# A change to a kernel

A Trainium2 kernel in raw Bass. Each change is traced through the code before it is run; then its result is given, and at the end why.

## The inputs

From the reference program:

~~~python
kernel_name = 'mk_adaln_d1_jaxref_r8_f4a0f6'
~~~

The reference program's inputs, by name, type and shape:

~~~text
L0_attn_x: float32 [2, 1024, 256]
L0_attn_Wq: float32 [256, 2048]
L0_attn_bq: float32 [2048]
L0_attn_Wk: float32 [256, 2048]
L0_attn_bk: float32 [2048]
L0_attn_Wv: float32 [256, 2048]
L0_attn_bv: float32 [2048]
L0_attn_Wo: float32 [2048, 256]
L0_attn_bo: float32 [256]
L0_ffn_wq_gate: int32 [704, 256]
L0_ffn_s_gate: float32 [704]
L0_ffn_wq_up: int32 [704, 256]
L0_ffn_s_up: float32 [704]
L0_ffn_wq_down: int32 [256, 704]
L0_ffn_s_down: float32 [256]
L0_c: float32 [2, 256]
L0_wmod: float32 [256, 1536]
~~~

## The kernel

This version passes the check below. Parts that the changes do not touch are left out, as marked.

~~~python
from contextlib import ExitStack
import numpy as np
import concourse.bass as bass
from concourse import mybir
F32 = mybir.dt.float32
F32R = mybir.dt.float32r
BF16 = mybir.dt.bfloat16
I32 = mybir.dt.int32
ALU = mybir.AluOpType
ACT = mybir.ActivationFunctionType
AX = mybir.AxisListType.X
P = 128
BATCH, SEQ, DIM = 2, 1024, 256
# ... lines 14 to 18 left out
NQ = SEQ // P
NTT = TOK // P
CH = 512
NCH = TOK // CH
HM = (HID + P - 1) // P
HLAST = HID - (HM - 1) * P
FULL = HM - 1
PAIRS = HEADS // 2
UNITS = 2 * BATCH
TILES = UNITS * NQ
SQUARE = 32
EPS = 1e-5
SCALE = DH ** -0.5
WHOLE = 256.0
ZERO_POINT = 128.0
MASKED = -3.0e38
COL_BQ, COL_BK, COL_BV = 0, HEADS, 2 * HEADS
COL_C = 3 * HEADS
COL_SG = COL_C + BATCH * KT
COL_SU = COL_SG + HM
COL_SD = COL_SU + HM
NCOLS = COL_SD + KT
SROWS = NCOLS - COL_SG
MOD_SA, MOD_CA, MOD_SB, MOD_CB, MOD_GA, MOD_GB = (KT * j for j in range(6))
LATE_PAIRS = [(which, p) for p in range(HM // 2) for which in range(2)]
DOWN_PAIRS = HM // 2
GU = 8
GU_F32 = 4
NORMAL_AT = {6: 2}
EARLY_NORMAL_AT = {9: 3}
TURN_AT = {7: (4,), 8: (5,), 13: (6,), 14: (7,)}
LOW_AT = {0: (2,), 1: (3,), 8: (4, 5), 14: (6,), 15: (7,)}
PAUSE_AT = {1: 1}
OUT_TILES = [(2 * n, 2) for n in range(NTT // 2 - 2)] + [(n, 1) for n in range(NTT - 4, NTT)]
ORDER = [0, 7, 1, 6, 2, 5, 3, 4]
P_AT = [0, 1, 9, 11, 0, 3, 9, 13]
P_BLOCKS = 18
ALL_UNITS = PAIRS * UNITS
SIDE = (7, 6)
SIDE_STEPS = [s for s in range(NQ) if ORDER[s] in SIDE]
N_SIDE = len(SIDE)
SIDE_SLOT = {7: 0, 6: 1, 5: 0}
SIDE_DMAS = (P // SQUARE) ** 2
def has_side(u, step):
    return step in SIDE_STEPS and u != ALL_UNITS - 1
T_GROUPS = [0 if s in SIDE_STEPS else (t + 4) // 4 for s, t in enumerate(ORDER)]
T_UNIT = sum(T_GROUPS)
def first_group(u, step):
    here = T_GROUPS if u != ALL_UNITS - 1 else [(t + 4) // 4 for t in ORDER]
    return sum(here[:step])
T_TOTAL = (ALL_UNITS - 1) * T_UNIT + first_group(ALL_UNITS - 1, NQ)
WQ, WK, WV, WO = range(4)
TENSOR_PLAN = """make:K0+ make:Q0+ scores:0 turn:6.0- turn:7.0- scores:1 scores:2 turn:7.1- make:P0- turn:0.0
        make:P1- scores:3 make:W00- make:K1+ scores:4 make:W01- turn:2.0 make:Q1+
        make:W10- scores:5 make:W11- make:V0 turn:4.0 scores:6 make:V1 turn:5.0 scores:7
        turn:5.1"""
SCALAR_PLAN = """out:K0+ exp:7- turn:6.0- exp:0 split:V out:Q0+ turn:7.0- turn:7.1- high:P0- turn:0.0 exp:1 exp:2
        high:P1- high:K0+ high:Q0+ exp:3 out:K1+ split:K side:1 turn:2.0 exp:4 out:Q1+
        split:Q exp:5 turn:4.0 high:V0 high:K1+ high:V1 turn:5.0 exp:6 split:O side:3 turn:5.1 high:Q1+"""
VECTOR_PLAN = """max:0 turn:6.0- turn:7.0- turn:7.1- max:1 low:P0- add:K0+ max:2 side:1 turn:0.0 add:Q0+ low:P1- max:3
        sum:W00- max:4 sum:W01- turn:2.0 sum:W10- side:3 max:5 sum:W11- add:K1+
        turn:4.0 max:6 low:V0 add:Q1+ low:V1 max:7 turn:5.0 turn:5.1"""
POOL_PLAN = """rotate:K0+ split:V rotate:Q0+ low:K0+ low:Q0+ side:1 rotate:K1+ split:K rotate:Q1+ split:Q low:K1+ side:3 low:Q1+
        split:O"""
SYNC_PLAN = """swap:K0+ swap:Q0+ side:1 swap:K1+ swap:Q1+ side:3"""
PLANS_0 = {
    TENSOR_PLAN: """make:P0- make:P1- mods:1 scores:0 xn:4 make:K0+ xn:5 scores:1 make:Q0+ xn:6 xn:7 scores:2 scores:3
        make:B0 turn:0.0 make:B1 scores:4 make:K1+ turn:2.0 scores:5 make:Q1+ make:V0
        turn:4.0 scores:6 make:V1 turn:5.0 scores:7 turn:5.1""",
    SCALAR_PLAN: """exp:0 out:K0+ xout:4 xout:5 exp:1 out:Q0+ xout:6 xout:7 exp:2 turn:0.0 exp:3 high:K0+ high:Q0+
        side:1 exp:4 out:K1+ turn:2.0 out:Q1+ exp:5 turn:4.0 high:V0 high:V1 high:K1+ turn:5.0 exp:6 split:O side:3 turn:5.1 high:Q1+""",
    VECTOR_PLAN: """max:0 max:1 xlow:4 xlow:5 max:2 side:1 max:3 add:K0+ xlow:6 xlow:7 turn:0.0 sum:B0 add:Q0+ sum:B1
        max:4 gates:0 turn:2.0 side:3 max:5
        turn:4.0 max:6 low:V0 add:K1+ low:V1 max:7 turn:5.0 add:Q1+ turn:5.1""",
    POOL_PLAN: """rotate:K0+ rotate:Q0+ low:K0+ low:Q0+ side:1 rotate:K1+ rotate:Q1+ low:K1+ side:3 low:Q1+ bias:0 split:O"""}
PLANS_30 = {
    TENSOR_PLAN: """make:K0+ make:Q0+ scores:0 turn:6.0- turn:7.0- scores:1 scores:2 turn:7.1- make:P0- turn:0.0
        make:P1- scores:3 make:W00- make:K1+ scores:4 make:W01- turn:2.0 make:Q1+
        make:W10- scores:5 make:W11- make:L0 make:L1 turn:4.0 scores:6 make:L2 make:L3 turn:5.0 scores:7
        make:L4 turn:5.1 make:L5""",
    SCALAR_PLAN: """out:K0+ exp:7- turn:6.0- exp:0 out:Q0+ turn:7.0- turn:7.1- float:3 high:P0- turn:0.0 exp:1 exp:2
        high:P1- high:K0+ high:Q0+ exp:3 out:K1+ side:1 turn:2.0 exp:4 out:Q1+
        exp:5 out:L0 turn:4.0 out:L1 high:K1+ out:L2 turn:5.0 out:L3 exp:6 side:3 turn:5.1 out:L4 high:Q1+ out:L5""",
    VECTOR_PLAN: """largest:0 max:0 turn:6.0- turn:7.0- turn:7.1- max:1 low:P0- add:K0+ max:2 side:1 turn:0.0 add:Q0+ largest:1
# ... lines 103 to 174 left out
class Span:
# ... lines 176 to 191 left out
    def tiles(self, u, step):
        return self.count(u * NQ + step, TILES)
    def passes(self, n):
        return self.count(n, 1)
    def groups(self, u, step, more=0):
        return self.count(u * T_UNIT + first_group(u, step) + more, UNITS * T_UNIT)
    def sides(self, u, step, more=0):
# ... lines 199 to 203 left out
def build(nc, x, wq, bq, wk, bk, wv, bv, wo, bo, wq_gate, s_gate, wq_up, s_up, wq_down, s_down, c, wmod,
          cos, sin, out):
    with ExitStack() as ctx:
        def sem(name):
            return ctx.enter_context(nc.semaphore(name))
        base = (nc.sbuf_base + 31) // 32 * 32
        KB = 1024
        A_HTH, A_HTL, A_Y = 0, 16 * KB, 32 * KB
        A_QK, A_V, A_PT = 48 * KB, 80 * KB, 112 * KB
        A_W, A_ROPE, A_RAW, A_P, A_SMALL = 148 * KB, 172 * KB, 188 * KB, 194 * KB, 194 * KB + 512 * P_BLOCKS
        A_WO, A_O = A_W + 12 * KB, A_W + 16 * KB
        A_SIDE = nc.sbuf_usable_end // 32 * 32 - base - 12 * KB
        small_at = [A_SMALL]
        def at(name, offset, shape, dt):
            return nc.alloc_sbuf_tensor_at(name, shape, dt, offset=base + offset)
        def small(name, shape, dt):
            size = int(np.prod(shape[1:])) * (2 if dt == BF16 else 4)
            t = at(name, small_at[0], shape, dt)
            small_at[0] += (size + 31) // 32 * 32
            return t
        hT_hi = at("hT_hi", A_HTH, [P, KT, TOK], F32R)
        hT_lo = at("hT_lo", A_HTL, [P, KT, TOK], F32R)
        y = at("y", A_Y, [P, NTT, DIM], F32)
        qk_hi = at("qk_hi", A_QK, [P, 2, 2, SEQ], F32R)
        qk_lo = at("qk_lo", A_QK + 16 * KB, [P, 2, 2, SEQ], F32R)
        v_hi = at("v_hi", A_V, [P, BATCH, NQ, 2 * DH], F32R)
        v_lo = at("v_lo", A_V + 16 * KB, [P, BATCH, NQ, 2 * DH], F32R)
        pT_hi = at("pT_hi", A_PT, [P, NQ + 1, CH], F32R)
        pT_lo = at("pT_lo", A_PT + 18 * KB, [P, NQ + 1, CH], F32R)
        w_hi = at("w_hi", A_W, [P, 3, KT, 2 * DH], F32R)
        w_lo = at("w_lo", A_W + 6 * KB, [P, 3, KT, 2 * DH], F32R)
        wo_hi = at("wo_hi", A_WO, [P, 2, DIM], F32R)
        wo_lo = at("wo_lo", A_WO + 2 * KB, [P, 2, DIM], F32R)
        o_hi = at("o_hi", A_O, [P, 2, CH], F32R)
        o_lo = at("o_lo", A_O + 4 * KB, [P, 2, CH], F32R)
        cos_sb = at("cos_sb", A_ROPE, [P, SEQ], F32)
        sin_sb = at("sin_sb", A_ROPE + 4 * KB, [P, SEQ], F32)
        straight = at("straight", A_ROPE + 8 * KB, [P, 2, CH], F32)
        swapped = at("swapped", A_ROPE + 12 * KB, [P, 2, CH], F32)
# ... lines 243 to 250 stand in the diff
        bq_s = small("bq_s", [P, HEADS], F32)
        tanh_c = small("tanh_c", [P, BATCH * KT], F32)
        silu_c = small("silu_c", [P, BATCH * KT], F32)
        mod = small("mod", [P, 6 * KT, BATCH], F32)
        sign = small("sign", [P, 2 * KT, BATCH], F32)
        magnitude = small("magnitude", [P, 2 * KT, BATCH], F32)
        bn = small("bn", [P, NTT, 6], F32)
        mv = small("mv", [P, NTT, 2], F32)
        var = small("var", [P, NTT], F32)
        root = small("root", [P, NTT], F32)
        rstd = small("rstd", [P, NTT], F32)
        newton = small("newton", [P, NTT], F32)
        neg_max = small("neg_max", [P, NQ], F32)
        row_sum = small("row_sum", [P, 2, NQ], F32)
        inv_sum = small("inv_sum", [P, 2, NQ], F32)
        assert small_at[0] <= A_SIDE, (small_at[0], A_SIDE)
        x_in = at("x_in", A_QK, [P, NTT, DIM], F32)
        wmod_a = at("wmod_a", A_QK + 24 * KB, [P, KT, 4, DIM], F32)
        xn = at("xn", A_PT, [P, NTT, DIM], F32)
        h32 = at("h32", A_PT + 28 * KB, [P, 4, CH], F32)
        wmod_g = at("wmod_g", A_V + 8 * KB, [P, KT, 2, DIM], F32)
        wo_all = at("wo_all", A_Y, [P, HEADS, DIM], F32)
        straight_b = at("straight_b", A_V + 24 * KB, [P, 2, CH], F32)
        swapped_b = at("swapped_b", A_V + 28 * KB, [P, 2, CH], F32)
        b_rows = at("b_rows", A_P, [3 * HEADS, P], F32)
        c_rows = at("c_rows", A_P + 512, [BATCH * KT, P], F32)
        s_rows = at("s_rows", A_O + 1024, [SROWS, P], F32)
        bo_wide = at("bo_wide", A_O, [P, DIM], F32)
        x2 = at("x2", A_QK, [P, NTT, DIM], F32)
        int_main = [at("int_gate", A_HTH, [P, 4, DIM], I32), at("int_up", A_HTH + 8 * KB, [P, 4, DIM], I32)]
        f_main = [at("f_gate", A_HTH, [P, 4, DIM], F32), at("f_up", A_HTH + 8 * KB, [P, 4, DIM], F32)]
        int_rest = at("int_rest", A_HTL, [P, 2, HM - 4, DIM], I32)
        f_rest = at("f_rest", A_HTL, [P, 2, HM - 4, DIM], F32)
        int_down = at("int_down", A_RAW, [P, KT, HM * P], I32)
        f_down = at("f_down", A_RAW, [P, KT, HM * P], F32)
        wg_hi = at("wg_hi", A_ROPE, [P, KT, 2 * HID], F32R)
        wg_full = [at("gate_full", A_V, [P, KT, HM * P], F32), at("up_full", A_V + 16 * KB, [P, KT, FULL * P], F32)]
# ... lines 288 to 296 left out
        wd_full = at("wd_full", A_QK + 16 * KB, [P, HM, DIM], F32)
        h2_32 = [at("h2_32a", A_HTH + 4 * KB, [P, 2, CH], F32), at("h2_32b", A_HTH + 12 * KB, [P, 2, CH], F32),
                 at("h2_32c", A_V + 8 * KB, [P, 2, CH], F32), at("h2_32d", A_V + 12 * KB, [P, 2, CH], F32)]
        g_row = [at("ga_row", A_V + 22 * KB, [P, BATCH, DIM], F32), at("gb_row", A_QK + 22 * KB, [P, BATCH, DIM], F32)]
        xn2 = [at("xn2_0", A_HTL + 4 * KB, [P, 4, DIM], F32), at("xn2_1", A_HTL + 12 * KB, [P, 4, DIM], F32),
               at("xn2_2", A_V + 24 * KB, [P, 4, DIM], F32), at("xn2_3", A_V + 28 * KB, [P, 4, DIM], F32)]
        gu = [at("gu_a", A_ROPE + 11 * KB, [P, 2, CH], F32), at("gu_b", A_PT + 32 * KB, [P, 2, CH], F32)]
        gu_hi = at("gu_hi", A_PT, [P, GU, CH], F32R)
        gu_lo = at("gu_lo", A_PT + 2 * KB * GU, [P, GU, CH], F32R)
        gated = at("gated", A_ROPE + 11 * KB, [P, DIM], F32)
        silu_g = at("silu_g", A_P + 4 * KB, [P, 2, CH], F32)
# ... lines 308 to 314 left out
        assert small_at[0] <= A_SIDE, (small_at[0], A_SIDE)
        ps_s = ctx.enter_context(nc.psum_tensor("ps_s", [P, 2, SEQ], F32))
        ps_t = ctx.enter_context(nc.psum_tensor("ps_t", [P, 2, CH], F32))
        ps_r = ctx.enter_context(nc.psum_tensor("ps_r", [P, 2, CH], F32))
# ... lines 319 to 356 left out
        squares_ready = sem("squares_ready")
        side_landed = {t: sem(f"side_landed{t}") for t in SIDE}
        side_hi_ready = {t: sem(f"side_hi_ready{t}") for t in SIDE}
        side_ready = {t: sem(f"side_ready{t}") for t in SIDE}
# ... lines 361 to 428 left out
        def turned_at(t, k0, k1):
            if t < 4:
                return lambda pT: pT.rearrange("p s q -> p (s q)")[:, t * P:t * P + (t + 1) * 3 * P]\
                    .rearrange("p (k q) -> p k q", q=3 * P)[:, :, 0:P]
            return lambda pT: pT[:, 9 - k1:9 - k0, (t - 4) * P:(t - 4) * P + P]
# ... lines 434 to 450 left out
        def _(sp):
            def load_w(j, n):
# ... lines 453 to 456 left out
                sp.dma_start(w_buffers[j][0], src).then_inc(raw_ready[j], 16)
            def load_x(n):
                sp.dma_start(x_in[:, 4 * n:4 * n + 4, :], x_t[:, 4 * n:4 * n + 4, :]).then_inc(x_ready[n], 16)
            def load_mod(j, part, done):
                sp.dma_start(wmod_a[:, :, j, :], wmod_t[:, :, part, :]).then_inc(done, 16)
            sp.dma_start(c_rows[:, :], c.rearrange("b (k p) -> (b k) p", p=P)).then_inc(c_ready, 16)
            load_x(0)
            load_x(1)
            load_mod(0, 0, wmod_a_ready)
            load_mod(1, 1, wmod_a_ready)
            for n, src in enumerate((bq, bk, bv)):
                sp.dma_start(b_rows[n * HEADS:n * HEADS + HEADS, :], src.rearrange("(h d) -> h d", d=DH))\
                    .then_inc(b_rows_ready, 16)
            load_w(WK, 0)
            load_w(WQ, 0)
            load_x(2)
            load_x(3)
            sp.dma_start(cos_sb[:, :], cos).then_inc(tables_ready, 16)
            sp.dma_start(sin_sb[:, :], sin).then_inc(tables_ready, 16)
            load_w(WV, 0)
            load_mod(2, 3, wmod_b_ready)
            load_mod(3, 4, wmod_b_ready)
            for j, part in enumerate((2, 5)):
                sp.dma_start(wmod_g[:, :, j, :], wmod_t[:, :, part, :]).then_inc(wmod_b_ready, 16)
            sp.wait_ge(zeroed, 1)
            for src, r0 in ((s_gate, 0), (s_up, HM)):
                sp.dma_start(s_rows[r0:r0 + HM - 1, :], src[0:(HM - 1) * P].rearrange("(m p) -> m p", p=P))\
                    .then_inc(s_rows_ready, 16)
                sp.dma_start(s_rows[r0 + HM - 1:r0 + HM, 0:HLAST],
                             src[(HM - 1) * P:HID].rearrange("(a p) -> a p", a=1)).then_inc(s_rows_ready, 16)
            sp.dma_start(s_rows[2 * HM:SROWS, :], s_down.rearrange("(k p) -> k p", p=P)).then_inc(s_rows_ready, 16)
            def swap_halves(ps, piece):
                q = RANK[piece] % 2
                src, dst = rope_buffers(piece)
                sp.wait_ge(straight_ready, ps.rank(piece, 1))
                half = DH // 2
                for a, b in ((0, half), (half, 0)):
                    sp.dma_start(dst[a:a + half, q, :], src[b:b + half, q, :])\
                        .then_inc(first_swapped[RANK[piece]] if piece in FIRST_QK else swapped_ready[q], 16)
            def move_squares(ps, u, step):
# ... lines 497 to 506 stand in the diff
                    for what, _, piece in unit_plan(SYNC_PLAN, u):
                        if what == "swap":
                            swap_halves(ps, piece)
                        else:
                            move_squares(ps, u, *piece)
                    if n < PAIRS and u % UNITS == 1:
                        for j, shared in ((WK, WK), (WQ, WQ), (WV, WO)):
                            sp.wait_ge(w_ready[shared], ps.passes(n))
                            load_w(j, ps.passes(n))
                    if n < PAIRS and u % UNITS == 2:
                        sp.wait_ge(w_ready[WV], ps.passes(n + 1))
                        load_w(WO, ps.passes(n))
            for piece in FIRST_QK:
                swap_halves(Span(0, 0), piece)
            sp.dma_start(bo_wide[:, :], bo.rearrange("(a n) -> a n", a=1).broadcast_to([P, DIM]))\
                .then_inc(wo_all_ready, 16)
            sp.dma_start(wo_all[:, :, :], wo_t).then_inc(wo_all_ready, 16)
            sp.wait_ge(w_ready[WV], 1)
            load_w(WO, 0)
            run(Span(0, 1))
            with sp.Fori(0, LAST) as i:
                run(Span(1, 1 + UNITS, i))
            sp.wait_ge(piece_made, PIECE_AT[("qk", ALL_UNITS - 3, 0, 1)] + 1)
            for n, src in enumerate((wq_gate, wq_up)):
                sp.dma_start(int_main[n][:, :, :], src[0:4 * P, :].rearrange("(m p) d -> p m d", p=P))\
                    .then_inc(ints_ready[n], 16)
                sp.dma_start(int_rest[:, n, 0, :], src[4 * P:5 * P, :]).then_inc(ints_ready[2], 16)
                sp.dma_start(int_rest[0:HLAST, n, 1, :], src[5 * P:HID, :]).then_inc(ints_ready[2], 16)
            run(Span(ALL_UNITS - 3, ALL_UNITS - 2))
            for j in range(4):
                sp.wait_ge(w_ready[j], PAIRS)
            down_src = wq_down.rearrange("(k p) h -> p k h", p=P)
            sp.dma_start(int_down[:, :, 0:HID], down_src).then_inc(ints_ready[3], 16)
            sp.dma_start(int_down[:, :, HID:HM * P], down_src[:, :, FULL * P:HID]).then_inc(ints_ready[3], 16)
            run(Span(ALL_UNITS - 2, ALL_UNITS - 1))
            def load_x2(n):
                sp.dma_start(x2[:, 4 * n:4 * n + 4, :], x_t[:, 4 * n:4 * n + 4, :]).then_inc(x2_in_ready[n], 16)
            sp.wait_ge(scores_ready, (ALL_UNITS - 1) * NQ)
            load_x2(0)
            load_x2(1)
            sp.wait_ge(scores_ready, ALL_UNITS * NQ)
            load_x2(2)
            load_x2(3)
            for first, size in OUT_TILES:
                sp.wait_ge(out_ready, first + size)
                sp.dma_start(out_t[:, first:first + size, :], y[:, first:first + size, :]).then_inc(stored, 16)
            sp.wait_ge(stored, 16 * len(OUT_TILES))
        @block.gpsimd
        def _(pool):
            pool.memset(s_rows[:, :], 0.0).then_inc(zeroed, 1)
            pool.memset(largest[:, :], 0.0).then_inc(largest_cleared, 1)
            pool.memset(ident[:, :], 0.0).then_inc(pool_chain, 1)
            pool.memset(mask_wide[:, :], 0.0).then_inc(pool_chain, 1)
            pool.wait_ge(pool_chain, 2)
            pool.affine_select(out=ident[:, :], in_=ident[:, :], compare_op=ALU.not_equal, fill=1.0, base=0,
                               pattern=[[-1, P]], channel_multiplier=1).then_inc(consts_ready, 1)
            pool.affine_select(out=mask_wide[:, SEQ - P:SEQ], in_=mask_wide[:, SEQ - P:SEQ], compare_op=ALU.is_ge,
                               fill=MASKED, base=0, pattern=[[-1, P]], channel_multiplier=1).then_inc(mask_ready, 1)
            def w_low(j, n):
                raw, hi, lo = w_buffers[j]
                pool.wait_ge(w_hi_ready[j], n + 1)
                pool.tensor_tensor(lo, raw, hi.bitcast(F32), ALU.subtract).then_inc(w_ready[j], 1)
            def rotate(ps, piece):
                q, chunk = RANK[piece] % 2, piece[3]
                pool.wait_ge(swapped_ready[q], ps.count((RANK[piece] - 4) // 2 * 32 + 32, PER_PASS["qk"] // 2 * 32))
                cs = slice(chunk * CH, chunk * CH + CH)
                pool.tensor_tensor(swapped[:, q, :], swapped[:, q, :], sin_sb[:, cs], ALU.mult)
                pool.tensor_tensor(straight[:, q, :], straight[:, q, :], cos_sb[:, cs], ALU.mult).then_inc(rotated, 1)
            def qk_low(ps, piece):
                _, unit, which, chunk = piece
                if piece == ("qk", 1, 1, 0):
                    pool.wait_ge(mod_ready, 2)
                pool.wait_ge(qk_hi_ready, ps.rank(piece, 1))
                hi, lo = qk_at(unit % 2, which, chunk * CH, CH)
                pool.tensor_tensor(lo, rope_buffers(piece)[0][:, RANK[piece] % 2, :], hi.bitcast(F32), ALU.subtract)\
                    .then_inc(qk_ready, 1)
            def side_low(ps, u, step):
                t = ORDER[step]
# ... lines 585 to 592 stand in the diff
            pool.wait_ge(tables_ready, 32)
            for n, piece in enumerate(FIRST_QK):
                buf = rope_buffers(piece)[1][:, n % 2, :]
                pool.wait_ge(first_swapped[n], 32)
                pool.tensor_tensor(buf, buf, sin_sb[:, piece[3] * CH:piece[3] * CH + CH], ALU.mult).then_inc(rotated, 1)
            def run(ps):
                for what, x, piece in ps.work(POOL_PLAN):
                    if what == "rotate":
                        rotate(ps, piece)
                    elif what == "low":
                        qk_low(ps, piece)
                    elif what == "side":
                        side_low(ps, x, *piece)
                    elif what == "bias":
                        pool.wait_ge(attn_bias_ready, 2)
                        pool.tensor_copy(y[:, 1:NTT, :], y[:, 0, None, :].broadcast_to([P, NTT - 1, DIM])).then_inc(y_added, 1)
                    else:
                        w_low(x, ps.passes(piece))
            run(Span(0, 1))
            with pool.Fori(0, LAST) as i:
                run(Span(1, 1 + UNITS, i))
            run(Span(1 + LAST * UNITS, ALL_UNITS + 1))
            def gate_rows(n):
                part = (slice(None), slice(4 * n, 4 * n + 4), slice(None))
                pool.tensor_tensor(y[part], y[part], g_row[0][:, n // 2, None, :].broadcast_to([P, 4, DIM]), ALU.mult)\
                    .then_inc(pool_chain, 1)
            def add_rows(n, chain):
                part = (slice(None), slice(4 * n, 4 * n + 4), slice(None))
                pool.wait_ge(x2_in_ready[n], 16)
                pool.wait_ge(pool_chain, chain)
                pool.tensor_tensor(x2[part], x2[part], y[part], ALU.add).then_inc(x2_ready, 1)
            def gate_wo():
                hi, lo = wo_hi[:, 1, :], wo_lo[:, 1, :]
                pool.wait_ge(piece_made, PIECE_AT[("wo", ALL_UNITS - 3, 1, 1)] + 1)
                pool.tensor_tensor(gated[:, :], hi.bitcast(F32), lo.bitcast(F32), ALU.add).then_inc(pool_chain, 1)
                pool.wait_ge(pool_chain, 5)
                pool.tensor_tensor(gated[:, :], gated[:, :], g_row[0][:, 1, :], ALU.mult).then_inc(gated_ready, 1)
            def gate_wo_low():
                pool.wait_ge(gated_hi_ready, 1)
                pool.tensor_tensor(wo_lo[:, 1, :], gated[:, :], wo_hi[:, 1, :].bitcast(F32), ALU.subtract).then_inc(wo_gated, 1)
# ... lines 633 to 648 left out
            def h2_low(n):
                pool.wait_ge(h2_hi_ready, n + 1)
                part = (slice(None), n % KT, slice(n // KT * CH, n // KT * CH + CH))
                pool.tensor_tensor(hT_lo[part], h2_at(n), hT_hi[part].bitcast(F32), ALU.subtract).then_inc(h2_ready, 1)
# ... lines 653 to 666 left out
            for n in range(NCH * HM - 2):
# ... lines 668 to 677 left out
                pool.tensor_tensor(low, gu_at(n, size), gu_hi[0:size, n % GU, :].bitcast(F32), ALU.subtract)\
# ... lines 679 to 682 left out
        def _(act):
            def w_high(j):
                raw, hi, _ = w_buffers[j]
                nc.scalar.activation(hi, raw, ACT.Copy).then_inc(w_hi_ready[j], 1)
# ... lines 687 to 697 left out
            def gate_out(ps, piece):
                act.wait_ge(piece_made, ps.pieces(piece))
                nc.scalar.activation(g_row[piece[1]][:, :, :],
                                     ps_r[:, ps.bank(piece), :].rearrange("p (b n) -> p b n", b=BATCH), ACT.Copy)\
                    .then_inc(g_ready, 1)
            def qk_high(ps, piece):
# ... lines 704 to 706 left out
                nc.scalar.activation(hi, rope_buffers(piece)[0][:, RANK[piece] % 2, :], ACT.Copy).then_inc(qk_hi_ready, 1)
            def v_high(ps, piece):
                _, pb, j = piece
                act.wait_ge(piece_made, ps.pieces(piece))
                nc.scalar.activation(v_hi[:, pb % BATCH, 2 * j:2 * j + 2, :],
                                     ps_r[:, ps.bank(piece), :].rearrange("p (t n) -> p t n", t=2),
                                     ACT.Copy).then_inc(v_hi_ready, 1)
            def o_high(ps, piece):
                act.wait_ge(piece_made, ps.pieces(piece))
                nc.scalar.activation(o_hi[:, piece[2], :], ps_r[:, ps.bank(piece), :], ACT.Copy).then_inc(o_hi_ready, 1)
            def col_out(first, size, n, src):
                act.wait_ge(cols_turned, n)
                nc.scalar.activation(cols[:, first:first + size], src[:, 0:size], ACT.Copy).then_inc(cols_ready, 1)
            def mod_out(n, src):
                first, last = ((MOD_SA, MOD_SB), (MOD_SB, MOD_GB + KT))[n]
                nc.scalar.activation(mod[:, first:last, :], src[:, 0:(last - first) * BATCH].rearrange("p (j b) -> p j b", b=BATCH),
                                     ACT.Copy).then_inc(mod_ready, 1)
# ... lines 724 to 753 left out
                w_high(j)
            act.wait_ge(gain_ready, 1)
            for n in range(GROUPS4 // 2):
                h_out(n)
            act.wait_ge(bq_ready, 1)
            act.wait_ge(raw_ready[WV], 16)
            w_high(WV)
            first = Span(0, 0)
            for n, piece in enumerate(FIRST_QK):
                qk_out(first, piece)
                if n == 1:
                    roots(2, slice(NTT // 2, NTT))
            for piece in FIRST_V:
                v_high(first, piece)
            whiten(8)
            whiten(9)
            qk_high(first, FIRST_QK[0])
            whiten(10)
            whiten(11)
            qk_high(first, FIRST_QK[1])
            v_high(first, ("v", 0, 2))
            whiten(12)
            whiten(13)
            qk_high(first, FIRST_QK[2])
            v_high(first, ("v", 0, 3))
            qk_high(first, FIRST_QK[3])
            late_mods_out()
            whiten(14)
            whiten(15)
            def turn_out(ps, u, step, j):
                k0, k1 = groups_of(ORDER[step])[j]
                act.wait_ge(turned, ps.groups(u, step, j + 1))
                nc.scalar.activation(
                    turned_at(ORDER[step], k0, k1)(pT_hi),
                    ps_t[:, (first_group(u, step) + j) % 2, 0:(k1 - k0) * P].rearrange("p (k q) -> p k q", q=P),
                    ACT.Copy).then_inc(pT_hi_ready, 1)
            def side_high(ps, u, step):
                t = ORDER[step]
# ... lines 792 to 798 stand in the diff
                act.wait_ge(max_ready, ps.tiles(u, step + 1))
                if u * NQ + step > 3:
                    act.wait_ge(turned, ps.groups(*divmod(u * NQ + step - 2, NQ)))
                    if has_side(*divmod(u * NQ + step - 3, NQ)):
                        act.wait_ge(squares_ready, ps.sides(*divmod(u * NQ + step - 3, NQ), 1))
                nc.scalar.activation(halved(t, probs[:, P_AT[step] * P:(P_AT[step] + t + 1) * P]), score_rows(step, t),
                                     ACT.Exp, bias=neg_max[:, t:t + 1], scale=-1.0,
                                     accum_out=row_sum[:, u % 2, t:t + 1]).then_inc(exp_ready, 1)
            def to_float(which):
                act.wait_ge(ints_ready[which], (16, 16, 64, 32)[which])
                if which < 2:
                    ins = nc.scalar.activation(f_main[which][:, :, :], int_main[which][:, :, :], ACT.Copy, bias=-ZERO_POINT)
                elif which == 2:
                    nc.scalar.activation(f_rest[:, :, 0, :], int_rest[:, :, 0, :], ACT.Copy, bias=-ZERO_POINT)
                    ins = nc.scalar.activation(f_rest[0:HLAST, :, 1, :], int_rest[0:HLAST, :, 1, :], ACT.Copy, bias=-ZERO_POINT)
                else:
                    ins = nc.scalar.activation(f_down[:, :, :], int_down[:, :, :], ACT.Copy, bias=-ZERO_POINT)
                ins.then_inc(wf_ready[which], 1)
            def late_out(ps, piece):
                which, first, size = late_span(piece[1])
                act.wait_ge(piece_made, ps.pieces(piece))
                src = ps_r[:, ps.bank(piece), 0:KT * size].rearrange("p (k h) -> p k h", k=KT)
                for full, _, h0, h1 in late_parts(which, first, size):
                    ins = nc.scalar.activation(full, src[:, :, h0:h1], ACT.Copy)
                ins.then_inc(late_full, 1)
            def down_out(ps, piece):
                n, bank = piece[1], ps.bank(piece)
                act.wait_ge(piece_made, ps.pieces(piece))
                nc.scalar.activation(wd_full[:, 2 * n:2 * n + 2, :],
                                     ps_r[:, bank, :].rearrange("p (m d) -> p m d", m=2), ACT.Copy).then_inc(down_full, 1)
            def normal(t):
                act.wait_ge(rstd2_ready, t // 8 + 1)
                nc.scalar.activation(xn2[t // 4][:, t % 4, :], x2[:, t, :], ACT.Identity, bias=shift_x2[:, t:t + 1],
                                     scale=rstd[:, t:t + 1]).then_inc(xn2_ready, 1)
            def h2_parts(n, src):
                k, b = n % KT, n // KT // 2
                shift, gain = mod[:, MOD_SB + k, b:b + 1], mod[:, MOD_CB + k, b:b + 1]
                nc.scalar.activation(h2_at(n), src, ACT.Identity, bias=shift, scale=gain)
# ... lines 837 to 852 left out
            def gu_high(n):
# ... lines 854 to 858 left out
                nc.scalar.activation(gu_hi[0:size, n % GU, :], gu_at(n, size), ACT.Copy).then_inc(gu_hi_ready, 1)
# ... lines 860 to 866 left out
            def do(ps, what, x, piece):
# ... lines 868 to 889 left out
                elif what == "gated":
                    act.wait_ge(gated_ready, 1)
                    nc.scalar.activation(wo_hi[:, 1, :], gated[:, :], ACT.Copy).then_inc(gated_hi_ready, 1)
# ... lines 893 to 916 left out
        def _(dve):
# ... lines 918 to 923 left out
            def norm(src, dst, tiles, tile_ready, done):
                moments(src, tiles, tile_ready)
                reciprocal_roots(tiles)
                normalise(src, dst, tiles, done)
# ... lines 928 to 949 left out
            def normalise(src, dst, tiles, done):
                for t in tiles:
                    ins = nc.vector.tensor_scalar(dst(t), src[:, t, :], mv[:, t, 0:1], rstd[:, t:t + 1],
                                                  ALU.subtract, ALU.mult)
# ... lines 954 to 966 left out
            def h_low(n):
                dve.wait_ge(hhi_ready, n + 1)
                part = (slice(None), n % KT, slice(n // KT * CH, n // KT * CH + CH))
                nc.vector.tensor_tensor(hT_lo[part], h32[:, n % 4, :], hT_hi[part].bitcast(F32), ALU.subtract)\
# ... lines 971 to 987 left out
            def v_low(ps, piece):
# ... lines 989 to 991 left out
                nc.vector.tensor_tensor(v_lo[part], ps_r[:, ps.bank(piece), :].rearrange("p (t n) -> p t n", t=2),
                                        v_hi[part].bitcast(F32), ALU.subtract).then_inc(v_ready, 1)
            def o_low(ps, piece):
                chunk = piece[2]
                dve.wait_ge(o_hi_ready, ps.rank(piece, 1))
                nc.vector.tensor_tensor(o_lo[:, chunk, :], ps_r[:, ps.bank(piece), :], o_hi[:, chunk, :].bitcast(F32),
                                        ALU.subtract).then_inc(o_ready, 1)
# ... lines 999 to 1002 left out
            def first_low(n):
# ... lines 1004 to 1006 left out
                nc.vector.tensor_tensor(lo, rope_buffers(FIRST_QK[n])[0][:, n % 2, :], hi.bitcast(F32), ALU.subtract)\
# ... lines 1008 to 1025 left out
            first_low(3)
            dve.wait_ge(mask_ready, 1)
            def bias_row(ps, piece):
                dve.wait_ge(piece_made, ps.pieces(piece))
                dve.wait_ge(wo_all_ready, 32)
                more = bo_wide[:, :]
                if piece[1] == 1:
                    dve.wait_ge(attn_bias_ready, 1)
                    more = y[:, 0, :]
                nc.vector.tensor_tensor(y[:, 0, :], ps_r[:, ps.bank(piece), 0:DIM], more, ALU.add)\
                    .then_inc(attn_bias_ready, 1)
            def gate_columns():
                gains(1)
                dve.wait_ge(cols_ready, 3)
                gates, scaled = mod[:, MOD_GA:MOD_GB + KT, :], mod[:, MOD_GB:MOD_GB + KT, :]
                nc.vector.tensor_scalar(sign[:, :, :], gates, 0.0, 2.0, ALU.is_ge, ALU.mult)
                link(nc.vector.scalar_tensor_tensor(magnitude[:, :, :], gates, -1.0, gates, ALU.mult, ALU.max))
                link(nc.vector.tensor_scalar(magnitude[:, :, :], magnitude[:, :, :], 0.25, None, ALU.max))
                link(nc.vector.scalar_tensor_tensor(gates, sign[:, :, :], -1.0, magnitude[:, :, :], ALU.add, ALU.mult))
                nc.vector.tensor_tensor(scaled, scaled, cols[:, COL_SD:COL_SD + KT, None].broadcast_to([P, KT, BATCH]),
                                        ALU.mult).then_inc(gates_ready, 1)
            def turn_low(ps, u, step, j):
                t = ORDER[step]
                k0, k1 = groups_of(t)[j]
                if u * T_UNIT + first_group(u, step) + j == 1:
                    dve.wait_ge(hT_ready, GROUPS4)
                dve.wait_ge(pT_hi_ready, ps.groups(u, step, j + 1))
                nc.vector.tensor_tensor(
                    turned_at(t, k0, k1)(pT_lo),
                    ps_t[:, (first_group(u, step) + j) % 2, 0:(k1 - k0) * P].rearrange("p (k q) -> p k q", q=P),
                    turned_at(t, k0, k1)(pT_hi).bitcast(F32), ALU.subtract).then_inc(pT_ready, 1)
            def side_squares(ps, u, step):
                t = ORDER[step]
                dve.wait_ge(exp_ready, ps.tiles(u, step + 1))
                v, before = (u, SIDE_STEPS[SIDE_STEPS.index(step) - 1]) if step != SIDE_STEPS[0] else (u - 1, SIDE_STEPS[-1])
                if v >= 0:
                    dve.wait_ge(side_landed[ORDER[before]], ps.units_done(v, 16 * SIDE_DMAS))
                for w, other in ((u, 7), (u - 1, 5), (u - 1, t)) if t == 5 else ((u - 1, 5), (u - 1, t)):
# ... lines 1064 to 1071 stand in the diff
                    dve.wait_ge(y_added, 1)
                if j == 0:
                    nc.vector.reciprocal(inv_sum[:, u % 2, 4 * chunk:4 * chunk + 4],
                                         row_sum[:, u % 2, 4 * chunk:4 * chunk + 4]).then_inc(inv_ready, 1)
                    dve.wait_ge(inv_ready, ps.count(RANK[piece] // 2 + 1, PER_PASS["wo"] // 2))
                dve.wait_ge(piece_made, ps.pieces(piece))
                total = y
                if u == ALL_UNITS - 1:
                    dve.wait_ge(x2_ready, 3 + chunk)
                    total = x2
                for s in range(2):
                    t = 4 * chunk + 2 * j + s
                    tt = unit_batch(u) * NQ + t
                    ins = nc.vector.scalar_tensor_tensor(
                        total[:, tt, :], ps_r[:, ps.bank(piece), s * DIM:s * DIM + DIM], inv_sum[:, u % 2, t:t + 1],
                        total[:, tt, :], ALU.mult, ALU.add)
                ins.then_inc(y_added, 1)
            def x2_moments(n):
                tiles = range(4 * n, 4 * n + 4)
                if n < 2:
                    dve.wait_ge(x2_ready, n + 1)
                else:
                    dve.wait_ge(y_added, 1 + 4 * (ALL_UNITS - 1) + 2 * (n - 1))
                for t in tiles:
                    last = nc.vector.bn_stats(bn[:, t, :], x2[:, t, :])
                link(last)
                for t in tiles:
                    last = nc.vector.bn_aggr(mv[:, t, :], bn[:, t, :])
                link(last)
                part = slice(tiles[0], tiles[-1] + 1)
                link(nc.vector.tensor_scalar(var[:, part], mv[:, part, 1], EPS, None, ALU.add))
            def x2_roots(n):
                part = slice(4 * n, 4 * n + 8)
                root_of = guess[:, part].bitcast(F32)
                link(nc.vector.tensor_scalar(guess[:, part], var[:, part].bitcast(I32), 1, None, ALU.arith_shift_right))
                link(nc.vector.tensor_scalar(guess[:, part], guess[:, part], -1.0, float(0x5f3759df), ALU.mult, ALU.add))
                for step in range(3):
                    link(nc.vector.scalar_tensor_tensor(newton[:, part], root_of, -0.5, root_of, ALU.mult, ALU.mult))
# ... lines 1110 to 1183 left out
            def finish(first, size, src):
                part = (slice(None), slice(first, first + size), slice(None))
                link(nc.vector.tensor_tensor(src, src, g_row[1][:, first // NQ, None, :].broadcast_to([P, size, DIM]), ALU.mult))
# ... lines 1187 to 1199 left out
            nc.vector.tensor_tensor(gu_lo[:, (last - 1) % GU, :], gu_at(last - 1, P),
                                    gu_hi[:, (last - 1) % GU, :].bitcast(F32), ALU.subtract).then_inc(gu_split, 1)
            dve.wait_ge(gu_hi_ready, last + 1)
            dve.wait_ge(gu_split, last)
            nc.vector.tensor_tensor(gu_hi[HLAST:P, last % GU, :], gu_at(last, HLAST),
                                    gu_hi[0:HLAST, last % GU, :].bitcast(F32), ALU.subtract).then_inc(gu_split, 1)
# ... lines 1206 to 1209 left out
        def _(pe):
# ... lines 1211 to 1247 left out
            def make(ps, piece):
                wait_bank(ps, piece)
                dst = ps_r[:, ps.bank(piece), :]
                if piece[0] == "qk":
# ... lines 1252 to 1254 left out
                    for k in range(KT):
                        ins = three(dst, w_at(which, k, u % 2 * DH, DH),
                                    h_at(k, unit_batch(u) * SEQ + chunk * CH, CH), k == 0, k == KT - 1)
                elif piece[0] == "v":
# ... lines 1259 to 1263 left out
                    for s in range(2):
                        for k in range(KT):
                            ins = three(dst[:, s * 2 * DH:s * 2 * DH + 2 * DH],
                                        h_at(k, pb % BATCH * SEQ + (2 * j + s) * P, P), w_at(WV, k, 0, 2 * DH),
                                        k == 0, k == KT - 1)
                elif piece[0] == "pv":
# ... lines 1270 to 1273 left out
                    step = max(s for s in range(NQ) if ORDER[s] // 4 == chunk)
                    pe.wait_ge(pT_ready, ps.groups(u, step + 1))
                    for t in SIDE if chunk == 1 and u != ALL_UNITS - 1 else ():
                        pe.wait_ge(side_ready[t], ps.units_done(u))
                    n_keys = 4 * chunk + 4
                    for k in range(n_keys):
                        q0 = max(0, k - 4 * chunk) * P
                        slot, col = (k, 0) if chunk == 0 else (8 - k, q0)
                        ins = three(dst[:, q0:CH], (v_hi[:, b, k, d0:d0 + DH], v_lo[:, b, k, d0:d0 + DH]),
                                    (pT_hi[:, slot, col:col + CH - q0], pT_lo[:, slot, col:col + CH - q0]),
                                    k == 0, k == n_keys - 1)
                elif piece[0] == "late":
                    which, first, size = late_span(piece[1])
                    pe.wait_ge(wf_ready[which if first < 4 * P else 2], 1)
                    for k in range(KT):
                        for h0 in range(0, size, P):
                            rows = min(P, size - h0)
                            ins = nc.tensor.transpose(dst[:, k * size + h0:k * size + h0 + rows],
                                                      f_at(which, (first + h0) // P)[0:rows, k * P:k * P + P],
                                                      ident[0:rows, 0:rows])
                elif piece[0] == "down":
                    pe.wait_ge(wf_ready[3], 1)
                    for m in (2 * piece[1], 2 * piece[1] + 1):
                        for k in range(KT):
                            at_ = m % 2 * DIM + k * P
                            ins = nc.tensor.transpose(dst[:, at_:at_ + P], f_down[:, k, m * P:m * P + P], ident[:, :])
                elif piece[0] == "bias":
                    pe.wait_ge(wo_all_ready, 32)
                    half = HEADS // 2
                    for h in range(piece[1] * half, piece[1] * half + half):
                        ins = nc.tensor.matmul(dst[:, 0:DIM], cols[:, COL_BV + h:COL_BV + h + 1].broadcast_to([P, P]),
                                               wo_all[:, h, :], start=h % half == 0, stop=h % half == half - 1)
                elif piece[0] == "width":
                    pe.wait_ge(largest_ready, 1)
                    ins = nc.tensor.transpose(dst[0:1, 0:P], largest_of[:, :], ident[:, :])
                elif piece[0] == "gate":
                    pe.wait_ge(gates_ready, 1)
                    for b in range(BATCH):
                        for k in range(KT):
                            column = mod[:, (MOD_GA, MOD_GB)[piece[1]] + k, b:b + 1]
                            ins = nc.tensor.matmul(dst[:, b * DIM + k * P:b * DIM + k * P + P],
                                                   column.broadcast_to([P, P]), ident[:, :], start=True, stop=True)
                else:
# ... lines 1317 to 1323 left out
                    for s in range(2):
                        q0 = (2 * j + s) * P
                        ins = three(dst[:, s * DIM:s * DIM + DIM],
# ... lines 1327 to 1329 left out
            def scores(ps, u, step):
                t = ORDER[step]
                if u * NQ + step == 0:
                    pe.wait_ge(cols_ready, 2)
                elif u * NQ + step == 1:
# ... lines 1335 to 1343 left out
            def turn(ps, u, step, j):
# ... lines 1345 to 1353 left out
                for k in range(k0, k1):
                    at_ = (k if t < 4 else k0 + k1 - 1 - k) - k0
                    ins = nc.tensor.transpose(ps_t[:, bank, at_ * P:at_ * P + P],
                                              probs[:, (P_AT[step] + k) * P:(P_AT[step] + k) * P + P], ident[:, :])
                ins.then_inc(turned, 1)
            pe.wait_ge(consts_ready, 1)
            def turn_rows(src, size, dst):
                nc.tensor.transpose(dst, src[:, :], ident[0:size, 0:size]).then_inc(cols_turned, 1)
            def modulation(n, dst):
                for j in ((0, 1), (2, 3, 4, 5))[n]:
                    for k in range(KT):
                        for kk in range(KT):
                            at_ = (KT * (j - 2 * n) + k) * BATCH
                            src = wmod_a[:, kk, j, k * P:k * P + P] if j < 4 else wmod_g[:, kk, j - 4, k * P:k * P + P]
                            ins = nc.tensor.matmul(dst[:, at_:at_ + BATCH], src,
# ... lines 1369 to 1462 left out
            def gate_up(n, wide_weights):
# ... lines 1464 to 1468 left out
                if n < 2:
                    pe.wait_ge(exp_ready, (ALL_UNITS - 1) * NQ + 7 + n)
# ... lines 1471 to 1484 left out
            def gate_up_part(dst, chunk, k, weights, wide_weights):
                hi, lo = h_at(k, chunk * CH, CH)
                if wide_weights:
                    nc.tensor.matmul(dst, weights[0], hi.bitcast(F32), start=k == 0, stop=False)
                    return nc.tensor.matmul(dst, weights[0], lo.bitcast(F32), start=False, stop=k == KT - 1)
                return two(dst, (weights[1], None), (hi, lo), k == 0, k == KT - 1)
# ... lines 1491 to 1545 left out
~~~

## The check

Each version is built for the chip and then run in the instruction-level simulator with its race detector on. The run must end, and the outputs must be finite and agree with the reference within bounds. A version can fail by a data race, a semaphore race, a deadlock, NaN or inf, wrong values, a read of memory that it has not written, or a refusal by the build. The simulator fills memory that was never written with NaN and refuses most reads of bytes that still belong to an earlier tile.

## Change 1, to the kernel above

~~~diff
--- before.py
+++ after.py
@@ -243,8 +243,8 @@
         w_raw = at("w_raw", A_RAW, [P, 3, KT, 2 * DH], F32)
         wo_raw = at("wo_raw", A_RAW + 4 * KB, [P, 2, DIM], F32)
         probs = at("probs", A_P, [P, P_BLOCKS * P], F32)
-        squares = at("squares", A_SIDE, [P, NQ, P], F32)
-        side_p = [at(f"side_p{n}", A_SIDE + (n + 1) * 4 * KB, [P, NQ, P], F32) for n in range(2)]
+        squares = at("squares", A_SIDE, [P, P // SQUARE, NQ, SQUARE], F32)
+        side_p = [at(f"side_p{n}", A_SIDE + (n + 1) * 4 * KB, [P, P // SQUARE, NQ, SQUARE], F32) for n in range(2)]
         ident = small("ident", [P, P], F32)
         mask_wide = small("mask_wide", [P, SEQ], BF16)
         cols = small("cols", [P, NCOLS], F32)
@@ -497,10 +497,10 @@
                 t = ORDER[step]
                 sp.wait_ge(squares_ready, ps.sides(u, step, 1))
                 dst = side_p[SIDE_SLOT[t]]
-                for i in range(0, P, SQUARE):
-                    for j in range(0, P, SQUARE):
-                        sp.dma_start(dst[j:j + SQUARE, 0:t + 1, i:i + SQUARE], squares[i:i + SQUARE, 0:t + 1, j:j + SQUARE])\
-                            .then_inc(side_landed[t], 16)
+                for i in range(P // SQUARE):
+                    for j in range(P // SQUARE):
+                        sp.dma_start(dst[j * SQUARE:j * SQUARE + SQUARE, i, 0:t + 1, :],
+                                     squares[i * SQUARE:i * SQUARE + SQUARE, j, 0:t + 1, :]).then_inc(side_landed[t], 16)
             def run(ps):
                 for u in ps.units:
                     n = u // UNITS + 1
@@ -585,8 +585,9 @@
                 if u == 0:
                     pool.wait_ge(hT_ready, GROUPS4)
                 pool.wait_ge(side_hi_ready[t], ps.units_done(u))
-                pool.tensor_tensor(turned_at(t, 0, t + 1)(pT_lo), side_p[SIDE_SLOT[t]][:, t::-1, :],
-                                   turned_at(t, 0, t + 1)(pT_hi).bitcast(F32), ALU.subtract).then_inc(side_ready[t], 1)
+                pool.tensor_tensor(turned_at(t, 0, t + 1)(pT_lo).rearrange("p k (i c) -> p k i c", c=SQUARE), side_p[SIDE_SLOT[t]].rearrange("p i k c -> p k i c")[:, t::-1, :, :],
+                                   turned_at(t, 0, t + 1)(pT_hi).bitcast(F32).rearrange("p k (i c) -> p k i c", c=SQUARE),
+                                   ALU.subtract).then_inc(side_ready[t], 1)
             w_low(WK, 0)
             w_low(WQ, 0)
             w_low(WV, 0)
@@ -792,7 +793,7 @@
                 act.wait_ge(side_landed[t], ps.units_done(u, 16 * SIDE_DMAS))
                 if u > 0:
                     act.wait_ge(piece_made, ps.pieces(("pv", u - 1, 1)))
-                nc.scalar.activation(turned_at(t, 0, t + 1)(pT_hi), side_p[SIDE_SLOT[t]][:, t::-1, :], ACT.Copy)\
+                nc.scalar.activation(turned_at(t, 0, t + 1)(pT_hi).rearrange("p k (i c) -> p k i c", c=SQUARE), side_p[SIDE_SLOT[t]].rearrange("p i k c -> p k i c")[:, t::-1, :, :], ACT.Copy)\
                     .then_inc(side_hi_ready[t], 1)
             def exponentials(ps, u, step):
                 t = ORDER[step]
@@ -1064,8 +1065,9 @@
                     if w >= 0 and other in SIDE and SIDE_SLOT[other] == SIDE_SLOT[t]:
                         dve.wait_ge(side_ready[other], ps.units_done(w))
                         break
-                nc.vector.transpose(squares[:, 0:t + 1, :].rearrange("p k q -> p (k q)"),
-                                    probs[:, P_AT[step] * P:(P_AT[step] + t + 1) * P]).then_inc(squares_ready, 1)
+                nc.vector.transpose(squares.rearrange("p j k c -> p k j c")[:, 0:t + 1, :, :],
+                                    probs[:, P_AT[step] * P:(P_AT[step] + t + 1) * P]
+                                    .rearrange("p (k j c) -> p k j c", k=t + 1, c=SQUARE)).then_inc(squares_ready, 1)
             def wo_add(ps, piece):
                 _, u, chunk, j = piece
                 if RANK[piece] == 0:
~~~

### Trace

1. The hunks, in order.
 - Hunk 1 reshapes `squares` and both `side_p` buffers from `[P, NQ, P]` to `[P, 4, NQ, 32]` F32, at the same offsets from A_SIDE.
 - Hunk 2 rewrites the 16 DMAs of `move_squares`. It touches `squares`, `side_p` and `side_landed`.
 - Hunk 3 rewrites the Pool subtract in `side_low`, with four-dim views of `pT_lo`, `side_p` and `pT_hi`. Its semaphore is `side_ready`.
 - Hunk 4 rewrites the ScalarE copy in `side_high`, from `side_p` to `pT_hi`. Its semaphore is `side_hi_ready`.
 - Hunk 5 rewrites the VectorE transpose from `probs` to `squares`. Its semaphore is `squares_ready`.

2. Space. The old tile has 8*128*4 = 4096 bytes per partition. The new one has 4*8*32*4 = 4096. Offsets A_SIDE, +4 KB and +8 KB stay disjoint, and the 12 KB reserve is unchanged. This closes.

3. Hunk 5, the transpose. Does the output view match the input? `squares.rearrange("p j k c -> p k j c")[:, 0:t + 1, :, :]` gives [128, 8, 4, 32] for t = 7, with element steps 32, 256 and 1. The input is (t+1)*128 = 1024 contiguous elements split by k = 8, c = 32, so j = 4 and the shape is [128, 8, 4, 32].
 For t = 6 both are [128, 7, 4, 32], 896 elements. Here the rearrange puts k on axis 1 before the slice, so the slice cuts key blocks.
 Each innermost run of 32 is one block of the 32x32 transpose that the Trainium skill describes for VectorE, so block (k, j) of a row group lands at `squares[.., j, k, :]`. Whether the builder accepts three free dims on this transpose is not settled by the skill, so that remains a small open risk. Both operands start at partition 0 in SBUF.

4. Hunk 2, the DMAs. The old code moved `squares[i.., 0:t+1, j..]` to `dst[j.., 0:t+1, i..]`. The new code has source `squares[i*32 : i*32+32, j, 0:t + 1, :]` and destination `dst[j*32 : j*32+32, i, 0:t + 1, :]`.
 - First trip, i = j = 0: partitions 0-31, slab 0, both [32, 8, 32] for t = 7.
 - Middle trip, i = 1, j = 2: source partitions 32-63, slab 2; destination partitions 64-95, slab 1. This puts query block 1 of key rows 64-95 in place.
 - Last trip, i = j = 3: partitions 96-127, slab 3.
 There are 16 DMAs of 16 each, so 256 = `16 * SIDE_DMAS`, with `SIDE_DMAS = (P // SQUARE) ** 2` = 16. Partitions are taken through dim 0 only. Each run is contiguous, 1024 bytes for t = 7 and 896 for t = 6. The wait `sp.wait_ge(squares_ready, ps.sides(u, step, 1))` stays. This closes.

5. After the DMAs, `side_p` has axes p, i (query block, size 4), k (key block, size 8) and c (32). The consumer must therefore reverse k and place i inside k.

6. Hunk 4, the ScalarE copy, at unit 0, step 1, where `ORDER[1]` = 7. The destination is `turned_at(7, 0, 8)(pT_hi)`. Since t >= 4 it is `pT[:, 9 - 8:9 - 0, 384:512]`, shape [128, 8, 128]. After `"p k (i c) -> p k i c"` with c = 32 it is [128, 8, 4, 32].
 The source is `side_p[0].rearrange("p i k c -> p i k c")[:, t::-1, :, :]`. Does this rearrange move k to axis 1, as the one in hunk 5 does? Its two sides are the same, so it is an identity, and axis 1 is still i with size 4.
 The slice `7::-1` falls on that axis. Clipped as Python slices are, it gives indices 3, 2, 1, 0 and shape [128, 4, 8, 32]. That disagrees with [128, 8, 4, 32] in two dims, although both count 1024 elements. If it is not clipped, index 7 is outside a dim of size 4, and the count would be [128, 8, 8, 32], 2048 elements. Neither matches.

7. Could equal totals let the t = 7 copy through to give only wrong values? The other side tile answers that. Step 3 has `ORDER[3]` = 6. The destination is `pT[:, 2:9, 256:384]`, viewed as [128, 7, 4, 32], 896 elements. The source slice `6::-1` on an axis of 4 gives [128, 4, 8, 32], 1024 elements.
 An activation writes one output per input, and here 1024 inputs face 896 outputs. No flattening reconciles the two, and key block 7 of slot 1, which no t = 6 DMA writes (`0:t + 1` = 0:7), would also be taken in. The operands are not a legal pair, and the instruction is traced when the kernel is built.

8. Hunk 3, the Pool subtract. `turned_at(t, 0, t + 1)(pT_lo)` and the bitcast `pT_hi` both become [128, t+1, 4, 32]. The middle operand is the same identity view, [128, 4, 8, 32] at best. For t = 7 the shapes are 8x4x32, 4x8x32 and 8x4x32. For t = 6 they are 7x4x32, 4x8x32 and 7x4x32. A `tensor_tensor` needs both inputs and its output to agree in element count, so for t = 6 this has the same fault. All three operands are in SBUF, legal for GpSimd, which does not rescue it.

9. Synchronisation. `side_landed`, `side_hi_ready`, `side_ready` and `squares_ready` keep their increments and counts. Each buffer keeps its whole-tile hand-over: the DVE waits `side_landed` of the tile before and `side_ready` of the slot's last user before the transpose. No new race appears in the printed lines.

10. Weighing. Hunks 1, 2 and 5 form a consistent layout, with the three-free-dim transpose the only open point. The identity rearranges in hunks 3 and 4 reverse the query-block axis rather than the key-block axis, and the operand shapes disagree for both side tiles, in element count too for t = 6. This is met while instructions are constructed, before any simulation, so it comes ahead of wrong values or stale reads. The forecast is a refusal by the build. If a shape check were absent for t = 7, wrong values would be the next candidate, but t = 6 still has no valid pairing.

Verdict before the run: the build refuses it (chance of passing: 2 in 100).

### Result

The version passed the check.

## Why change 1 passed

A near version was refused by the build:

~~~text
AssertionError: Cannot rearrange SBTensorHandle or PSumTensorHandle across different partitions
  line 450, in build: @block.sync
  line 526, in _: run(Span(0, 1))
  line 511, in run: move_squares(ps, u, *piece)
  line 501, in move_squares: sp.dma_start(dst[:, i, 0:t + 1, :].rearrange("(j p) k c -> j p k c", p=SQUARE),
~~~

From that version to this one:

~~~diff
--- before.py
+++ after.py
@@ -59,5 +59,5 @@
 N_SIDE = len(SIDE)
 SIDE_SLOT = {7: 0, 6: 1, 5: 0}
-SIDE_DMAS = P // SQUARE
+SIDE_DMAS = (P // SQUARE) ** 2
 def has_side(u, step):
     return step in SIDE_STEPS and u != ALL_UNITS - 1
@@ -499,7 +499,7 @@
                 dst = side_p[SIDE_SLOT[t]]
                 for i in range(P // SQUARE):
-                    sp.dma_start(dst[:, i, 0:t + 1, :].rearrange("(j p) k c -> j p k c", p=SQUARE),
-                                 squares[i * SQUARE:i * SQUARE + SQUARE, :, 0:t + 1, :].rearrange("p j k c -> j p k c"))\
-                        .then_inc(side_landed[t], 16)
+                    for j in range(P // SQUARE):
+                        sp.dma_start(dst[j * SQUARE:j * SQUARE + SQUARE, i, 0:t + 1, :],
+                                     squares[i * SQUARE:i * SQUARE + SQUARE, j, 0:t + 1, :]).then_inc(side_landed[t], 16)
             def run(ps):
                 for u in ps.units:
~~~

The side path now holds `squares` as p, j, k, c and `side_p` as p, i, k, c, while `pT_hi` needs the key block k before the query block i, with k reversed. The line that secures this is `side_p[SIDE_SLOT[t]].rearrange("p i k c -> p k i c")[:, t::-1, :, :]`. It moves k to axis 1 before slicing. For t = 7 it gives [128, 8, 4, 32] and for t = 6 [128, 7, 4, 32], the shapes of the `pT_hi` and `pT_lo` views.

The other risky place is the block exchange between partitions. The near version wrote `dst[:, i, 0:t + 1, :].rearrange("(j p) k c -> j p k c", p=SQUARE)`, splitting the partition axis. The build refused it: "Cannot rearrange SBTensorHandle or PSumTensorHandle across different partitions". The passing version loops over j and slices `dst[j * SQUARE:j * SQUARE + SQUARE, i, 0:t + 1, :]`, so partitions come from dim 0 alone. The builder's message decides this; the skill's DMA page states a related rule, that later dims stepping whole partitions mis-address on trn2. The near form on a chip is not run.

Sixteen DMAs adding 16 each give 256, which equals `16 * SIDE_DMAS`.

The trace in hindsight. The forecast was wrong. Step 6 misquoted the source as `rearrange("p i k c -> p i k c")` and called it an identity. The printed line reads `"p i k c -> p k i c"`, so axis 1 is k with size 8, and `t::-1` reverses key blocks t down to 0. The error was assuming the quotation right without comparing it with the diff.

Steps 7 and 8 inherit it. For t = 6 the source has 7*4*32 = 896 elements, equal to the destination, and all three Pool operands agree. Key block 7, unwritten for t = 6, is not read. The finding in step 10 falls with them, so the passing version has none of the faults named. Step 5 had stated the correct requirement, which the real line meets. Step 3 left the three-free-dim transpose open; this run shows that the builder accepts it. Steps 2 and 4 hold when recounted.

To carry over. When a change permutes a buffer's layout, copy each `rearrange` string exactly from the diff and recompute every operand's shape for each tile size. Check also that an SBUF-side DMA takes partitions from dim 0 alone.
